# Down-projection schedule: all four down products of a unit grouped in one place, one PSUM bank per tile, with stores and rescales moved to match

A Trainium2 kernel in raw Bass, reviewed for correctness before it was run.

## The reference

~~~python
import numpy as np
import jax
import jax.numpy as jnp
def _softmax(x, axis=-1):
    return jax.nn.softmax(x, axis=axis)
def _gelu(x):
    return jax.nn.gelu(x, approximate=True)
def _silu(x):
    return jax.nn.silu(x)
def _sigmoid(x):
    return jax.nn.sigmoid(x)
def _layernorm(x, axis=-1, eps=1e-05):
    m = jnp.mean(x, axis=axis, keepdims=True)
    v = jnp.var(x, axis=axis, keepdims=True)
    return (x - m) / jnp.sqrt(v + eps)
def _scatter_add(tgt, idx, src, axis=0):
    return tgt.at[idx].add(src)
def _segment_sum(src, seg, n):
    return jax.ops.segment_sum(src, seg, n)
kernel_name = 'mk_cond_seq_d1_seqx_r4_389f8b'
def setup_inputs(seed: int=0):
    np.random.seed(seed)
    _w = jnp.asarray
    def _rec_inputs():
        import jax
        import jax.numpy as jnp
        _rk = jax.random.key(seed)
        x = -0.0003929 + 0.9999 * jax.random.normal(jax.random.fold_in(_rk, 1), (32, 256, 256), jnp.float32)
        _lenS = 256 - jax.random.randint(jax.random.fold_in(_rk, 7), (32,), 0, max(1, 256 // 4) + 1, jnp.int32)
        _lenS2 = 256 - jax.random.randint(jax.random.fold_in(_rk, 8), (32,), 0, max(1, 256 // 4) + 1, jnp.int32)
        cond_256 = -0.0209273 + 1.04763 * jax.random.normal(jax.random.fold_in(_rk, 11), (32, 64), jnp.float32)
        return (x, cond_256)
    x, cond_256 = _rec_inputs()
    def _L0_cond_setup():
        import jax, jax.numpy as jnp
        import numpy as np
        EPS = 1e-06
        def act_quant(x):
            scale = 127.0 / jnp.clip(jnp.max(jnp.abs(x), axis=-1, keepdims=True), 1e-05, None)
            return jnp.clip(jnp.round(x * scale), -128.0, 127.0) / scale
        def weight_quant(w):
            scale = 1.0 / jnp.clip(jnp.mean(jnp.abs(w)), 1e-05, None)
            return jnp.clip(jnp.round(w * scale), -1.0, 1.0) / scale
        key = jax.random.key(seed)
        k0, k1, k2, k3, k4 = jax.random.split(key, 5)
        B, S, D, FF, C = (4, 1024, 256, 1024, 64)
        return {'x': jax.random.normal(k0, (B, S, D), jnp.float32), 'cond': jax.random.normal(k1, (B, C), jnp.float32), 'norm_w': jax.random.normal(k2, (D, C), jnp.float32) * 0.02, 'up_w': jax.random.normal(k3, (2 * FF, D), jnp.float32) * 0.02, 'down_w': jax.random.normal(k4, (D, FF), jnp.float32) * 0.02}
    _L0_cond_all = _L0_cond_setup()
    _L0_cond_in = {k: v for k, v in _L0_cond_all.items() if k in ('norm_w', 'up_w', 'down_w')}
    del _L0_cond_all
    return {'x': x, 'cond_256': cond_256, 'L0_cond_norm_w': _L0_cond_in['norm_w'], 'L0_cond_up_w': _L0_cond_in['up_w'], 'L0_cond_down_w': _L0_cond_in['down_w']}
def reference(x, cond_256, L0_cond_norm_w, L0_cond_up_w, L0_cond_down_w):
    import jax
    import jax.numpy as jnp
    def _L0_cond_ref(x, cond, norm_w, up_w, down_w):
        import jax, jax.numpy as jnp
        import numpy as np
        EPS = 1e-06
        def act_quant(x):
            scale = 127.0 / jnp.clip(jnp.max(jnp.abs(x), axis=-1, keepdims=True), 1e-05, None)
            return jnp.clip(jnp.round(x * scale), -128.0, 127.0) / scale
        def weight_quant(w):
            scale = 1.0 / jnp.clip(jnp.mean(jnp.abs(w)), 1e-05, None)
            return jnp.clip(jnp.round(w * scale), -1.0, 1.0) / scale
        scale = cond @ norm_w.T + 1.0
        ms = jnp.mean(x * x, axis=-1, keepdims=True)
        h = x * (scale[:, None, :] * jax.lax.rsqrt(ms + EPS))
        u = h @ up_w.T
        val, gate = jnp.split(u, 2, axis=-1)
        h = val * jax.nn.gelu(gate, approximate=False)
        hq = h + jax.lax.stop_gradient(act_quant(h) - h)
        wq = down_w + jax.lax.stop_gradient(weight_quant(down_w) - down_w)
        y = hq @ wq.T
        return y + x
    x = _L0_cond_ref(x, cond_256, L0_cond_norm_w, L0_cond_up_w, L0_cond_down_w)
    return x
_drawn_inputs = setup_inputs
def setup_inputs(seed=0):
    import zlib
    import numpy as np
    out = dict(_drawn_inputs(seed))
    spreads = {}
    factors = {'cond_256': 8.0, 'L0_cond_norm_w': 8.0}
    for name, (base, spread) in spreads.items():
        noise = np.random.default_rng([zlib.crc32(name.encode()), seed]).standard_normal(out[name].shape)
        drawn = base * np.exp(spread * noise) if base else spread * noise
        out[name] = jnp.asarray(drawn.astype(out[name].dtype))
    for name, factor in factors.items():
        out[name] = (out[name] * factor).astype(out[name].dtype)
    return out
~~~

## The kernel before

This version passed the check below.

~~~python
from contextlib import ExitStack
import concourse.bass as bass
from concourse import mybir
P = 128
def build(nc, x, x_t, cond_norm, up_w_t, down_w_t, out):
    fp32, fp32r, bf16, i16 = mybir.dt.float32, mybir.dt.float32r, mybir.dt.bfloat16, mybir.dt.int16
    ALU, ACT, AX = mybir.AluOpType, mybir.ActivationFunctionType, mybir.AxisListType
    B, _, _, D = x.shape
    D = x.shape[3]
    TPB = x.shape[2]
    C = cond_norm.shape[0] // 2
    KD = D // P
    NP = up_w_t.shape[0]
    W = up_w_t.shape[4]
    FF = NP * W
    KF = FF // P
    TILES = B * TPB
    UNIT = 4
    UNITS = TILES // UNIT
    RMS_EPS = 1e-6
    CLIP = 1e-5
    ROUND = 1.5 * 2.0 ** 23
    ctx = ExitStack()
    with ctx:
        def sb(name, shape, dt):
            return ctx.enter_context(nc.sbuf_tensor(name, shape, dt))
        def ps(name, shape, dt):
            return ctx.enter_context(nc.psum_tensor(name, shape, dt))
        def sem(name):
            return ctx.enter_context(nc.semaphore(name))
        up_raw = sb("up_raw", [P, NP * 2, KD, W], fp32)
        up_hi = sb("up_hi", [P, NP * 2, KD, W], fp32r)
        up_lo = sb("up_lo", [P, NP * 2, KD, W], fp32r)
        down_raw = sb("down_raw", [P, KF, D], fp32)
        down_tmp = sb("down_tmp", [P, KF, D], fp32)
        down_t = sb("down_t", [P, KF, D], bf16)
        cond_norm_sb = sb("cond_norm_sb", [KD * C, B + P], fp32)
        scale_t = sb("scale_t", [P, KD, B], fp32)
        ones = sb("ones", [P, P], fp32)
        ident = sb("ident", [P, P], bf16)
        minus_half = sb("minus_half", [P, 1], fp32)
        rms_eps = sb("rms_eps", [P, 1], fp32)
        abs_sum = sb("abs_sum", [P, 1], fp32)
        mean_abs = sb("mean_abs", [P, 1], fp32)
        down_scale = sb("down_scale", [P, 1], fp32)
        x_all = sb("x_all", [P, B, TPB, D], fp32)
        xt_in = [sb(f"xt_in{i}", [P, KD, TPB, P], fp32) for i in range(2)]
        scaled = [sb(f"scaled{i}", [P, KD, P], fp32) for i in range(2)]
        a_hi = [sb(f"a_hi{i}", [P, KD, P], fp32r) for i in range(UNIT)]
        a_lo = [sb(f"a_lo{i}", [P, KD, P], fp32r) for i in range(UNIT)]
        squares = [sb(f"squares{i}", [P, D], fp32) for i in range(2)]
        mean_sq = sb("mean_sq", [P, UNIT], fp32)
        mean_sq_eps = sb("mean_sq_eps", [P, UNIT], fp32)
        rstd = sb("rstd", [P, UNIT], fp32)
        gelu = [sb(f"gelu{i}", [P, W], fp32) for i in range(NP)]
        h = [sb(f"h{i}", [P, FF], fp32) for i in range(2)]
        h_max = sb("h_max", [P, UNIT], fp32)
        last_max = sb("last_max", [P, 3], fp32)
        q_step = sb("q_step", [P, UNIT], fp32)
        q_scale = sb("q_scale", [P, UNIT], fp32)
        y_scale = sb("y_scale", [P, 2 * UNIT], fp32)
        q_rounded = [sb(f"q_rounded{i}", [P, FF], fp32) for i in range(2)]
        q = [sb(f"q{i}", [P, FF], bf16) for i in range(2)]
        q_t = [sb(f"q_t{i}", [P, KF, P], bf16) for i in range(2 * UNIT)]
        y_sb = [sb(f"y_sb{i}", [P, TPB, D], fp32) for i in range(4)]
        p_gate = [ps(f"p_gate{i}", [P, W], fp32) for i in range(NP)]
        p_val = [ps(f"p_val{i}", [P, W], fp32) for i in range(NP)]
        p_y = [ps(f"p_y{i}", [P, 512], fp32) for i in range(4)]
        scale_bank = [p_y[0], p_y[3]]
        filler = [nc.const_aps.tensor(1.0, (P, n), bf16) for n in (P, 256)]
        TAIL = TILES - UNIT - 3
        p_tail = [p_y[1], p_y[2], p_y[3], p_y[0], p_gate[0], p_val[0]]
        p_last = [p_gate[1][:, :].bitcast(bf16), p_val[1][:, :].bitcast(bf16)]
        HALF = FF // 2
        LAST_AT = TILES - 2
        COLS = D // 2
        last_bank = [p_y[1], p_y[2]]
        def y_bank(u, j):
            static = isinstance(u, int) and UNIT * u + j >= TAIL
            return p_tail[UNIT * u + j - TAIL] if static else p_y[j % 2]
        up_in = [sem(f"up_in{i}") for i in range(NP * 2 * KD)]
        down_in = sem("down_in")
        cond_norm_in = sem("cond_norm_in")
        xt_landed = [sem(f"xt_landed{i}") for i in range(2)]
        x_landed = [sem(f"x_landed{i}") for i in range(2)]
        stored = [sem(f"stored{i}") for i in range(4)]
        consts_ready = sem("consts_ready")
        ident_ready = sem("ident_ready")
        pool_step = sem("pool_step")
        dve_step = sem("dve_step")
        last_step = sem("last_step")
        last_rounded = sem("last_rounded")
        last_q = [sem(f"last_q{i}") for i in range(2)]
        last_qt = [sem(f"last_qt{i}") for i in range(2)]
        last_qt_ready = [sem(f"last_qt_ready{i}") for i in range(2)]
        scale_done = sem("scale_done")
        scale_ready = sem("scale_ready")
        up_hi_ready = sem("up_hi_ready")
        up_lo_ready = sem("up_lo_ready")
        abs_ready = sem("abs_ready")
        total_done = sem("total_done")
        ternary_step = sem("ternary_step")
        down_ready = sem("down_ready")
        y_scale_ready = sem("y_scale_ready")
        first_a_ready = sem("first_a_ready")
        a_ready = sem("a_ready")
        a_hi_ready = sem("a_hi_ready")
        second_a_hi_ready = sem("second_a_hi_ready")
        squares_done = sem("squares_done")
        rstd_ready = sem("rstd_ready")
        gate_done = sem("gate_done")
        val_done = sem("val_done")
        gelu_done = sem("gelu_done")
        h_done = sem("h_done")
        q_rounded_ready = sem("q_rounded_ready")
        q_ready = sem("q_ready")
        qt_landed = [sem(f"qt_landed{i}") for i in range(2 * UNIT)]
        y_done = sem("y_done")
        y_ready = sem("y_ready")
        def slot(u, j):
            return (j + UNIT, 1) if isinstance(u, int) and u == UNITS - 1 else (j, u + 1)
        def downs_at(j, first, last):
            if first or j % TPB:
                return 0
            return TPB if not last else int(j == 0)
        def early(t, c):
            return t + TPB * c
        def y_slot(u, i):
            return i + 2 if isinstance(u, int) and u == UNITS - 1 else i
        def units(eng, body, last=None):
            body(0, True)
            with eng.Fori(1, UNITS) as u:
                body(u, False)
        block = ctx.enter_context(nc.Block())
        @block.sync
        def _(sp):
            def load_xt(u, i):
                sp.dma_start(xt_in[i][:, :, :, :].rearrange("p k j q -> p (k j q)"),
                             x_t[bass.ds(2 * u + i, 1)].rearrange("b p k j q -> p (b k j q)")).then_inc(xt_landed[i], 16)
            def load_x(u, i):
                b = 2 * u + i
                sp.dma_start(x_all[:, bass.ds(b, 1), :, :],
                             x[bass.ds(b, 1)].rearrange("b p j d -> p b j d")).then_inc(x_landed[i], 16)
            def store(u, i):
                b = 2 * u + i
                n = y_slot(u, i)
                sp.wait_ge(y_ready, UNIT * u + TPB * i + TPB)
                sp.dma_start(out[bass.ds(b, 1)].rearrange("b p j d -> p b j d"),
                             y_sb[n][:, :, :].rearrange("p (b j) d -> p b j d", b=1)).then_inc(stored[n], 16)
            tiles = sp.alloc_register("tiles")
            def transpose(u, j):
                count = UNIT * u + j + 1
                if not isinstance(u, int):
                    sp.reg_mov(tiles, count)
                    count = tiles
                sp.wait_ge(q_ready, 1)
                sp.wait_ge(q_ready, count)
                n, _ = slot(u, j)
                sp.dma_start_transpose(q_t[n][:, :, :], q[j % 2][:, :]).then_inc(qt_landed[n], 16)
            def load_up(c, k):
                sp.dma_start(up_raw[:, c, k, :], up_w_t[c // 2, c % 2, :, k, :]).then_inc(up_in[c * KD + k], 16)
            sp.dma_start(cond_norm_sb[:, :], cond_norm).then_inc(cond_norm_in, 16)
            load_xt(0, 0)
            load_up(0, 1)
            load_up(1, 0)
            load_up(1, 1)
            load_x(0, 0)
            for c in (2, 3):
                for k in range(KD):
                    load_up(c, k)
            load_xt(0, 1)
            sp.dma_start(down_raw[:, :, :], down_w_t).then_inc(down_in, 16)
            load_x(0, 1)
            sp.wait_ge(first_a_ready, KD * TPB)
            load_xt(1, 0)
            sp.wait_ge(squares_done, TPB)
            load_x(1, 0)
            def unit(u, first, last):
                for j in range(UNIT):
                    i = j // TPB
                    if j >= 1:
                        transpose(u, j - 1)
                    elif not first:
                        transpose(u - 1, UNIT - 1)
                    if j % TPB == 0 and not first and not last:
                        store(u - 1, i)
                    if j % TPB == TPB - 1 and not last and not (first and j == 1):
                        sp.wait_ge(a_ready, UNIT * u + j - 1)
                        sp.wait_ge(squares_done, UNIT * u + j)
                        load_xt(u + 1, i)
                        load_x(u + 1, i)
            unit(0, True, False)
            with sp.Fori(1, UNITS - 1) as u:
                unit(u, False, False)
            unit(UNITS - 1, False, True)
            store(UNITS - 2, 0)
            store(UNITS - 2, 1)
            store(UNITS - 1, 0)
            sp.wait_ge(y_ready, TILES - 1)
            sp.dma_start(out[B - 1, :, 0, :], y_sb[3][:, 0, :]).then_inc(stored[3], 16)
            sp.wait_ge(y_ready, TILES + 1)
            sp.dma_start(out[B - 1, :, 1, COLS:D], y_sb[3][:, 1, COLS:D]).then_inc(stored[3], 16)
            for i in range(2):
                sp.wait_ge(stored[i], 16 * UNITS)
            sp.wait_ge(stored[2], 16)
            sp.wait_ge(stored[3], 16 * 3)
        @block.gpsimd
        def _(pool):
            pool.memset(ones[:, :], 1.0).then_inc(consts_ready, 1)
            pool.memset(minus_half[:, :], -0.5).then_inc(pool_step, 1)
            pool.memset(rms_eps[:, :], RMS_EPS).then_inc(pool_step, 1)
            pool.memset(ident[:, :], 0.0).then_inc(pool_step, 1)
            pool.wait_ge(pool_step, 3)
            pool.affine_select(out=ident[:, :], in_=ident[:, :], compare_op=ALU.not_equal, fill=1.0, base=0,
                               pattern=[[-1, P]], channel_multiplier=1).then_inc(ident_ready, 1)
            pool.wait_ge(scale_ready, KD)
            BEFORE, PER_TILE = 3 + 2, 3
            def mean(t, j):
                pool.wait_ge(squares_done, t + 1)
                pool.tensor_tensor(mean_sq_eps[:, j:j + 1], mean_sq[:, j:j + 1], rms_eps[:, :],
                                   ALU.add).then_inc(pool_step, 1)
            def root(j, step):
                pool.wait_ge(pool_step, step)
                pool.tensor_tensor(rstd[:, j:j + 1], mean_sq_eps[:, j:j + 1], minus_half[:, :],
                                   ALU.pow).then_inc(rstd_ready, 1)
            def product(u, j):
                i, half = j // TPB, j % TPB
                scale = scale_t[:, :, bass.ds(2 * u + i, 1)].to_broadcast([P, KD, P])
                pool.tensor_tensor(scaled[j % 2][:, :, :], xt_in[i][:, :, half, :], scale,
                                   ALU.mult).then_inc(pool_step, 1)
                pool.tensor_tensor(a_hi[j][:, :, :], xt_in[i][:, :, half, :], scale,
                                   ALU.mult).then_inc(pool_step, 1)
            def low_part(j, step):
                pool.wait_ge(pool_step, step)
                pool.tensor_tensor(a_lo[j][:, :, :], scaled[j % 2][:, :, :], a_hi[j][:, :, :].bitcast(fp32),
                                   ALU.subtract).then_inc(a_ready, 1)
            mean(0, 0)
            root(0, 4)
            mean(1, 1)
            root(1, 5)
            for j in range(TPB, UNIT):
                if j % TPB == 0:
                    pool.wait_ge(xt_landed[j // TPB], 16)
                product(0, j)
                low_part(j, BEFORE + PER_TILE * (j - 2) + 2)
                mean(j, j)
                root(j, BEFORE + PER_TILE * (j - 2) + 3)
            with pool.Fori(1, UNITS) as u:
                for j in range(UNIT):
                    t = UNIT * u + j
                    step = BEFORE + PER_TILE * (t - 2)
                    if j % TPB == 0:
                        pool.wait_ge(xt_landed[j // TPB], 16 * (u + 1))
                    pool.wait_ge(val_done, NP * (t - 2))
                    mean(t, j)
                    product(u, j)
                    low_part(j, step + 3)
                    root(j, step + 3)
        @block.scalar
        def _(act):
            def square(u, j, first=False):
                if not (first and j < 2):
                    act.wait_ge(squares_done, UNIT * u + j - 1)
                i = j // TPB
                if j % TPB == 0:
                    act.wait_ge(x_landed[i], 16 * (u + 1))
                b = 2 * u + i
                act.activation(squares[j % 2][:, :], x_all[:, bass.ds(b, 1), j % TPB, :].rearrange("p b d -> p (b d)"), ACT.Square,
                               scale=D ** -0.5, accum_out=mean_sq[:, j:j + 1]).then_inc(squares_done, 1)
            def integers(u, j, first):
                t = UNIT * u + j
                act.wait_ge(q_rounded_ready, t + 1)
                if not (first and j < 2):
                    before = (u, j - 2) if j >= 2 else (u - 1, j - 2 + UNIT)
                    n, count = slot(*before)
                    act.wait_ge(qt_landed[n], 16 * count)
                act.activation(q[j % 2][:, :], q_rounded[j % 2][:, :], ACT.Copy, bias=-ROUND).then_inc(q_ready, 1)
            def high_part(c, k):
                act.wait_ge(up_in[c * KD + k], 16)
                act.activation(up_hi[:, c, k, :], up_raw[:, c, k, :], ACT.Copy).then_inc(up_hi_ready, 1)
            def early_gelu(t, c):
                n = early(t, c)
                act.wait_ge(rstd_ready, t + 1)
                act.wait_ge(gate_done, n + 1)
                if c:
                    act.wait_ge(h_done, n - 1)
                act.activation(gelu[t][:, :], p_gate[t][:, :], ACT.Gelu,
                               scale=rstd[:, t:t + 1]).then_inc(gelu_done, 1)
            act.wait_ge(consts_ready, 1)
            act.dma_start(up_raw[:, 0, 0, :], up_w_t[0, 0, :, 0, :]).then_inc(up_in[0], 16)
            act.preload_act_table(ACT.Gelu)
            high_part(0, 0)
            act.wait_ge(xt_landed[0], 16)
            for k in range(KD):
                act.wait_ge(scale_ready, k + 1)
                act.activation(a_hi[1][:, k, :], xt_in[0][:, k, 1, :], ACT.Copy,
                               scale=scale_t[:, k, 0:1]).then_inc(second_a_hi_ready, 1)
            high_part(0, 1)
            for k in range(KD):
                high_part(1, k)
            square(0, 0, True)
            square(0, 1, True)
            high_part(2, 0)
            early_gelu(0, 0)
            high_part(2, 1)
            high_part(3, 0)
            high_part(3, 1)
            early_gelu(1, 0)
            early_gelu(0, 1)
            act.wait_ge(down_in, 16)
            act.activation(down_tmp[:, :, :], down_raw[:, :, :], ACT.Abs, accum_out=abs_sum[:, :]).then_inc(abs_ready, 1)
            square(0, 2)
            early_gelu(1, 1)
            integers(0, 0, True)
            square(0, 3)
            def unit(u, first, last=False):
                for j in range(TPB if first else 0, UNIT):
                    t = UNIT * u + j
                    act.wait_ge(rstd_ready, t + 1)
                    for c in range(NP):
                        act.wait_ge(gate_done, NP * t + c + 1)
                        act.wait_ge(h_done, NP * (t - 1) + c + 1)
                        act.activation(gelu[c][:, :], p_gate[c][:, :], ACT.Gelu,
                                       scale=rstd[:, j:j + 1]).then_inc(gelu_done, 1)
                        if c == 0 and j >= 1:
                            integers(u, j - 1, first)
                        elif c == 0:
                            integers(u - 1, UNIT - 1, False)
                    if j + 2 < UNIT:
                        square(u, j + 2)
                    elif not last:
                        square(u + 1, j + 2 - UNIT)
                    if first and j == TPB:
                        act.wait_ge(ternary_step, 4)
                        act.activation(down_t[:, :, :], down_tmp[:, :, :], ACT.Copy, bias=-ROUND).then_inc(down_ready, 1)
            unit(0, True)
            with act.Fori(1, UNITS - 1) as u:
                unit(u, False)
            unit(UNITS - 1, False, last=True)
            act.wait_ge(last_rounded, 1)
            n, count = slot(UNITS - 1, UNIT - 3)
            act.wait_ge(qt_landed[n], 16 * count)
            act.activation(q[1][:, 0:HALF], q_rounded[1][:, 0:HALF], ACT.Copy, bias=-ROUND).then_inc(last_q[0], 1)
            act.wait_ge(last_qt[0], 1)
            act.activation(q_t[-1][:, 0:KF // 2, :], p_last[0][:, 0:HALF].rearrange("p (k t) -> p k t", t=P),
                           ACT.Copy).then_inc(last_qt_ready[0], 1)
            act.wait_ge(y_ready, TILES)
            act.dma_start(out[B - 1, :, 1, 0:COLS], y_sb[3][:, 1, 0:COLS]).then_inc(stored[3], 16)
        @block.vector
        def _(dve):
            for i in range(2):
                dve.sem_inc(stored[i], 16)
            for k in range(KD):
                dve.wait_ge(scale_done, k + 1)
                nc.vector.tensor_scalar(scale_t[:, k, :], scale_bank[k][:, 0:B], 1.0, None,
                                        ALU.add).then_inc(scale_ready, 1)
            dve.wait_ge(xt_landed[0], 16)
            for k in range(KD):
                dve.wait_ge(scale_ready, k + 1)
                nc.vector.tensor_scalar(a_hi[0][:, k, :], xt_in[0][:, k, 0, :], scale_t[:, k, 0:1], None,
                                        ALU.mult).then_inc(a_hi_ready, 1)
            def x_low_part(t):
                for k in range(KD):
                    dve.wait_ge(second_a_hi_ready if t else a_hi_ready, k + 1)
                    nc.vector.scalar_tensor_tensor(a_lo[t][:, k, :], xt_in[0][:, k, t, :], scale_t[:, k, 0:1],
                                                   a_hi[t][:, k, :].bitcast(fp32),
                                                   op0=ALU.mult, op1=ALU.subtract).then_inc(first_a_ready, 1)
            def low_part(c, k):
                dve.wait_ge(up_hi_ready, c * KD + k + 1)
                nc.vector.tensor_tensor(up_lo[:, c, k, :], up_raw[:, c, k, :], up_hi[:, c, k, :].bitcast(fp32),
                                        ALU.subtract).then_inc(up_lo_ready, 1)
            def early_h(t, c):
                n = early(t, c)
                dve.wait_ge(rstd_ready, t + 1)
                dve.wait_ge(val_done, n + 1)
                dve.wait_ge(gelu_done, n + 1)
                nc.vector.scalar_tensor_tensor(h[t][:, c * W:(c + 1) * W], p_val[t][:, :], rstd[:, t:t + 1],
                                               gelu[t][:, :], op0=ALU.mult, op1=ALU.mult).then_inc(h_done, 1)
            def ternary(stage):
                if stage == 0:
                    dve.wait_ge(total_done, 1)
                    nc.vector.tensor_scalar(mean_abs[:, :], p_y[1][:, 0:1], 1.0 / (FF * D), CLIP,
                                            ALU.mult, ALU.max).then_inc(ternary_step, 1)
                    dve.wait_ge(ternary_step, 1)
                    nc.vector.reciprocal(down_scale[:, :], mean_abs[:, :]).then_inc(ternary_step, 1)
                    dve.wait_ge(ternary_step, 2)
                    nc.vector.tensor_scalar(down_tmp[:, :, :], down_raw[:, :, :], down_scale[:, 0:1], ROUND,
                                            ALU.mult, ALU.add).then_inc(ternary_step, 1)
                if stage == 1:
                    dve.wait_ge(ternary_step, 3)
                    nc.vector.tensor_scalar(down_tmp[:, :, :], down_tmp[:, :, :], ROUND + 1.0, ROUND - 1.0,
                                            ALU.min, ALU.max).then_inc(ternary_step, 1)
            PER_TILE = 3
            def finish(u, j):
                i, half = j // TPB, j % TPB
                t = UNIT * u + j
                dve.wait_ge(y_done, t + 1)
                dve.wait_ge(y_scale_ready, t + 1)
                n, m = y_slot(u, i), slot(u, j)[0]
                if half == 0 and n == i:
                    dve.wait_ge(stored[i], 16 * (u + 1))
                nc.vector.scalar_tensor_tensor(y_sb[n][:, half, :], y_bank(u, j)[:, 0:D], y_scale[:, m:m + 1],
                                               x_all[:, bass.ds(2 * u + i, 1), half, :].rearrange("p b d -> p (b d)"),
                                               op0=ALU.mult, op1=ALU.add).then_inc(y_ready, 1)
            def last_quantised(t, s):
                j = t % UNIT
                dve.wait_ge(h_done, NP * (t + 1))
                nc.vector.tensor_reduce(last_max[:, 2:3], h[s][:, HALF:FF], axis=AX.X, op=ALU.max,
                                        apply_absolute_value=True).then_inc(last_step, 1)
                dve.wait_ge(last_step, 3)
                nc.vector.tensor_scalar(q_step[:, j:j + 1], last_max[:, 2:3], last_max[:, 1:2], 1.0 / 127.0,
                                        ALU.max, ALU.mult).then_inc(last_step, 1)
                dve.wait_ge(last_step, 4)
                nc.vector.reciprocal(q_scale[:, j:j + 1], q_step[:, j:j + 1]).then_inc(last_step, 1)
                finish(TAIL // UNIT, TAIL % UNIT)
                dve.wait_ge(q_ready, t - 1)
                dve.wait_ge(last_step, 5)
                for half, done in ((0, last_rounded), (1, last_step)):
                    cols = slice(half * HALF, (half + 1) * HALF)
                    nc.vector.tensor_scalar(q_rounded[s][:, cols], h[s][:, cols], q_scale[:, j:j + 1], ROUND,
                                            ALU.mult, ALU.add).then_inc(done, 1)
                m = slot(t // UNIT, j)[0]
                nc.vector.tensor_scalar(y_scale[:, m:m + 1], q_step[:, j:j + 1], mean_abs[:, 0:1], None,
                                        ALU.mult).then_inc(y_scale_ready, 1)
                n, count = slot(t // UNIT, j - 2)
                dve.wait_ge(qt_landed[n], 16 * count)
                dve.wait_ge(last_step, 6)
                nc.vector.tensor_scalar(q[s][:, HALF:FF], q_rounded[s][:, HALF:FF], ROUND, None,
                                        ALU.subtract).then_inc(last_q[1], 1)
            def quantised(u, j, t):
                s = j % 2
                step = PER_TILE * t
                is_early = isinstance(u, int) and u == 0 and j < TPB
                if is_early:
                    dve.wait_ge(h_done, early(j, NP - 1) + 1)
                else:
                    dve.wait_ge(h_done, NP * (t + 1))
                nc.vector.tensor_reduce(h_max[:, j:j + 1], h[s][:, :], axis=AX.X, op=ALU.max,
                                        apply_absolute_value=True).then_inc(dve_step, 1)
                dve.wait_ge(dve_step, step + 1)
                nc.vector.tensor_scalar(q_step[:, j:j + 1], h_max[:, j:j + 1], CLIP, 1.0 / 127.0,
                                        ALU.max, ALU.mult).then_inc(dve_step, 1)
                dve.wait_ge(dve_step, step + 2)
                nc.vector.reciprocal(q_scale[:, j:j + 1], q_step[:, j:j + 1]).then_inc(dve_step, 1)
                if not is_early:
                    dve.wait_ge(q_ready, t - 1)
                dve.wait_ge(dve_step, step + 3)
                nc.vector.tensor_scalar(q_rounded[s][:, :], h[s][:, :], q_scale[:, j:j + 1], ROUND,
                                        ALU.mult, ALU.add).then_inc(q_rounded_ready, 1)
            def rescale(u, j):
                m = slot(u, j)[0]
                nc.vector.tensor_scalar(y_scale[:, m:m + 1], q_step[:, j:j + 1], mean_abs[:, 0:1], None,
                                        ALU.mult).then_inc(y_scale_ready, 1)
            x_low_part(0)
            low_part(0, 0)
            x_low_part(1)
            low_part(0, 1)
            for k in range(KD):
                low_part(1, k)
            low_part(2, 0)
            low_part(2, 1)
            low_part(3, 0)
            early_h(0, 0)
            low_part(3, 1)
            early_h(1, 0)
            early_h(0, 1)
            quantised(0, 0, 0)
            early_h(1, 1)
            quantised(0, 1, 1)
            def unit(u, first, last=False):
                for j in range(TPB if first else 0, UNIT):
                    t, s = UNIT * u + j, j % 2
                    dve.wait_ge(rstd_ready, t + 1)
                    for c in range(NP):
                        dve.wait_ge(val_done, NP * t + c + 1)
                        dve.wait_ge(gelu_done, NP * t + c + 1)
                        nc.vector.scalar_tensor_tensor(h[s][:, c * W:(c + 1) * W], p_val[c][:, :],
                                                       rstd[:, j:j + 1], gelu[c][:, :],
                                                       op0=ALU.mult, op1=ALU.mult).then_inc(h_done, 1)
                        if first and j == TPB:
                            ternary(c)
                        if first and j == TPB and c == 0:
                            for done in range(TPB):
                                rescale(0, done)
                        if last and j == UNIT - 1 and c == 0:
                            dve.wait_ge(h_done, NP * t + 1)
                            nc.vector.tensor_reduce(last_max[:, 0:1], h[s][:, 0:HALF], axis=AX.X, op=ALU.max,
                                                    apply_absolute_value=True).then_inc(last_step, 1)
                            dve.wait_ge(last_step, 1)
                            nc.vector.tensor_scalar(last_max[:, 1:2], last_max[:, 0:1], CLIP, None,
                                                    ALU.max).then_inc(last_step, 1)
                        if downs_at(j, first, last) > c:
                            finish(u - 1, j + c)
                    if last and j == UNIT - 1:
                        last_quantised(t, s)
                        break
                    quantised(u, j, t)
                    rescale(u, j)
            unit(0, True)
            with dve.Fori(1, UNITS - 1) as u:
                unit(u, False)
            unit(UNITS - 1, False, last=True)
            for t in range(TAIL + 1, TILES - 1):
                finish(t // UNIT, t % UNIT)
                if t == TAIL + 2:
                    dve.wait_ge(last_qt[1], 1)
                    nc.vector.tensor_copy(q_t[-1][:, KF // 2:KF, :],
                                          p_last[1][:, 0:HALF].rearrange("p (k t) -> p k t", t=P)
                                          ).then_inc(last_qt_ready[1], 1)
            dve.wait_ge(y_scale_ready, TILES)
            for half in range(2):
                dve.wait_ge(y_done, TILES + half)
                cols = slice(half * COLS, (half + 1) * COLS)
                nc.vector.scalar_tensor_tensor(y_sb[3][:, 1, cols], last_bank[half][:, 0:COLS], y_scale[:, 7:8],
                                               x_all[:, B - 1, 1, cols], op0=ALU.mult,
                                               op1=ALU.add).then_inc(y_ready, 1)
        @block.tensor
        def _(pe):
            def keep_busy(times):
                for _ in range(times):
                    nc.tensor.matmul(p_y[2][:, 0:256], filler[0], filler[1], start=True, stop=True)
            keep_busy(13)
            pe.wait_ge(cond_norm_in, 16)
            for k in range(KD):
                rows = slice(k * C, (k + 1) * C)
                nc.tensor.matmul(scale_bank[k][:, 0:B], cond_norm_sb[rows, B:B + P], cond_norm_sb[rows, 0:B],
                                 start=True, stop=True).then_inc(scale_done, 1)
            keep_busy(6)
            def first_product(t, which, k):
                bank = (p_gate, p_val)[which][t]
                pe.wait_ge(up_hi_ready, which * KD + k + 1)
                pe.wait_ge(second_a_hi_ready if t else a_hi_ready, k + 1)
                nc.tensor.matmul(bank[:, :], a_hi[t][:, k, :], up_hi[:, which, k, :], start=(k == 0), stop=False)
            def x_low_product(t, which, k):
                bank = (p_gate, p_val)[which][t]
                pe.wait_ge(first_a_ready, t * KD + k + 1)
                nc.tensor.matmul(bank[:, :], a_lo[t][:, k, :], up_hi[:, which, k, :], start=False, stop=False)
            def weight_low_product(t, which, k):
                bank, done = ((p_gate, gate_done), (p_val, val_done))[which]
                pe.wait_ge(up_lo_ready, which * KD + k + 1)
                product = nc.tensor.matmul(bank[t][:, :], a_hi[t][:, k, :], up_lo[:, which, k, :],
                                           start=False, stop=(k == KD - 1))
                if k == KD - 1:
                    product.then_inc(done, 1)
            def first_gate():
                first_product(0, 0, 0)
                first_product(1, 0, 0)
                x_low_product(0, 0, 0)
                first_product(0, 0, 1)
                first_product(1, 0, 1)
                x_low_product(0, 0, 1)
                weight_low_product(0, 0, 0)
                weight_low_product(1, 0, 0)
                x_low_product(1, 0, 0)
                x_low_product(1, 0, 1)
                weight_low_product(0, 0, 1)
                weight_low_product(1, 0, 1)
            def first_val():
                for k in range(KD):
                    for t in range(TPB):
                        first_product(t, 1, k)
                    for t in range(TPB):
                        x_low_product(t, 1, k)
                    for t in range(TPB):
                        weight_low_product(t, 1, k)
            def second_block(t):
                n = early(t, 1)
                for which, bank, done, read in ((0, p_gate[t], gate_done, gelu_done), (1, p_val[t], val_done, h_done)):
                    col = 2 + which
                    pe.wait_ge(read, n - 1)
                    for k in range(KD):
                        if t == 0:
                            pe.wait_ge(up_hi_ready, col * KD + k + 1)
                        nc.tensor.matmul(bank[:, :], a_hi[t][:, k, :], up_hi[:, col, k, :], start=(k == 0), stop=False)
                        nc.tensor.matmul(bank[:, :], a_lo[t][:, k, :], up_hi[:, col, k, :], start=False, stop=False)
                    for k in range(KD):
                        if t == 0:
                            pe.wait_ge(up_lo_ready, col * KD + k + 1)
                        last = nc.tensor.matmul(bank[:, :], a_hi[t][:, k, :], up_lo[:, col, k, :],
                                                start=False, stop=(k == KD - 1))
                    last.then_inc(done, 1)
            def up(u, j, c):
                t = UNIT * u + j
                if c == 0:
                    pe.wait_ge(a_ready, t - 1)
                for which, bank, done, read in ((0, p_gate[c], gate_done, gelu_done), (1, p_val[c], val_done, h_done)):
                    col = 2 * c + which
                    pe.wait_ge(read, NP * (t - 1) + c + 1)
                    products = [(a_lo[j], up_hi), (a_hi[j], up_lo), (a_hi[j], up_hi)]
                    for n, (a, w) in enumerate(products):
                        for k in range(KD):
                            last = nc.tensor.matmul(bank[:, :], a[:, k, :], w[:, col, k, :],
                                                    start=(n == 0 and k == 0),
                                                    stop=(n == len(products) - 1 and k == KD - 1))
                    last.then_inc(done, 1)
            def down(u, j):
                t = UNIT * u + j
                n, count = slot(u, j)
                pe.wait_ge(qt_landed[n], 16 * count)
                bank = y_bank(u, j)
                if bank in p_gate:
                    pe.wait_ge(gelu_done, NP * (TILES - 1) + p_gate.index(bank) + 1)
                elif bank in p_val:
                    pe.wait_ge(h_done, NP * (TILES - 1) + p_val.index(bank) + 1)
                elif isinstance(u, int) and t >= TAIL and bank is p_y[0]:
                    pe.wait_ge(y_ready, TAIL)
                for k in range(KF):
                    last = nc.tensor.matmul(bank[:, 0:D], q_t[n][:, k, :], down_t[:, k, :],
                                            start=(k == 0), stop=(k == KF - 1))
                last.then_inc(y_done, 1)
            def last_down():
                for half in range(2):
                    pe.wait_ge(y_ready, TAIL + 1 + half)
                    for k in range(KF):
                        if half == 0 and k % (KF // 2) == 0:
                            pe.wait_ge(last_qt_ready[k // (KF // 2)], 1)
                        last = nc.tensor.matmul(last_bank[half][:, 0:COLS], q_t[-1][:, k, :],
                                                down_t[:, k, half * COLS:(half + 1) * COLS],
                                                start=(k == 0), stop=(k == KF - 1))
                    last.then_inc(y_done, 1)
            def unit(u, first, last=False):
                for j in range(TPB if first else 0, UNIT):
                    up(u, j, 0)
                    for n in range(downs_at(j, first, last)):
                        down(u - 1, j + n)
                    if first and j == TPB:
                        pe.wait_ge(consts_ready, 1)
                        pe.wait_ge(abs_ready, 1)
                        nc.tensor.matmul(p_y[1][:, 0:1], ones[:, :], abs_sum[:, :], start=True,
                                         stop=True).then_inc(total_done, 1)
                    up(u, j, 1)
            first_gate()
            first_val()
            for t in range(TPB):
                second_block(t)
            unit(0, True)
            pe.wait_ge(down_ready, 1)
            with pe.Fori(1, UNITS - 1) as u:
                unit(u, False)
            unit(UNITS - 1, False, last=True)
            for t in range(TAIL, TILES):
                if t == LAST_AT:
                    pe.wait_ge(ident_ready, 1)
                    for half in range(2):
                        pe.wait_ge(last_q[half], 1)
                        for k in range(KF // 2):
                            col = half * HALF + k * P
                            last = nc.tensor.transpose(p_last[half][:, k * P:(k + 1) * P], q[1][:, col:col + P],
                                                       ident[:, :])
                        last.then_inc(last_qt[half], 1)
                if t < TILES - 1:
                    down(t // UNIT, t % UNIT)
            last_down()
def kernel(x, cond_256, L0_cond_norm_w, L0_cond_up_w, L0_cond_down_w):
    import numpy as np
    import concourse.bacc as bacc
    from concourse.bass_utils import run_bass_kernel_spmd
    B, S, D = x.shape
    KD, TPB = D // P, S // P
    FF = L0_cond_down_w.shape[1]
    W = 512
    tokens = np.ascontiguousarray(x).reshape(B, P, TPB, D)
    laid = {
        "x": tokens,
        "x_t": np.ascontiguousarray(tokens.reshape(B, P, TPB, KD, P).transpose(0, 4, 3, 2, 1)),
        "cond_norm": np.ascontiguousarray(np.concatenate(
            [np.concatenate([np.asarray(cond_256).T, np.asarray(L0_cond_norm_w).T[:, k * P:(k + 1) * P]], axis=1)
             for k in range(KD)], axis=0)),
        "up_w_t": np.ascontiguousarray(
            np.asarray(L0_cond_up_w).reshape(2, FF // W, W, KD, P)[::-1].transpose(1, 0, 4, 3, 2)),
        "down_w_t": np.ascontiguousarray(np.asarray(L0_cond_down_w).reshape(D, FF // P, P).transpose(2, 1, 0)),
    }
    nc = bacc.Bacc("TRN2", target_bir_lowering=False, num_devices=1)
    args = [nc.dram_tensor(name, a.shape, mybir.dt.from_np(a.dtype), kind="ExternalInput").ap()
            for name, a in laid.items()]
    out = nc.dram_tensor("out", (B, P, TPB, D), mybir.dt.float32, kind="ExternalOutput").ap()
    build(nc, *args, out)
    r = run_bass_kernel_spmd(nc, [laid], core_ids=[0])
    return r.results[0]["out"].reshape(B, S, D)
~~~

## The change

The kernel pipelines a gated MLP with an int8-style quantised down projection in units of four tiles. This version runs all four down products of the previous unit together, after the first half of tile 1's up projection, giving each its own bank `p_y[0..3]` instead of alternating two. The Vector engine drains two of them after each half of tile 1, and both stores follow at tile 2. One extra wait on the transpose queue protects the transposed slot that is now read later, and the first tile's output scale is computed after the old one has been used.

~~~diff
--- before.py
+++ after.py
@@ -76,9 +76,9 @@
         COLS = D // 2
         last_bank = [p_y[1], p_y[2]]
         def y_bank(u, j):
             static = isinstance(u, int) and UNIT * u + j >= TAIL
-            return p_tail[UNIT * u + j - TAIL] if static else p_y[j % 2]
+            return p_tail[UNIT * u + j - TAIL] if static else p_y[j]
         up_in = [sem(f"up_in{i}") for i in range(NP * 2 * KD)]
         down_in = sem("down_in")
         cond_norm_in = sem("cond_norm_in")
         xt_landed = [sem(f"xt_landed{i}") for i in range(2)]
@@ -119,11 +119,11 @@
         y_ready = sem("y_ready")
         def slot(u, j):
             return (j + UNIT, 1) if isinstance(u, int) and u == UNITS - 1 else (j, u + 1)
         def downs_at(j, first, last):
-            if first or j % TPB:
+            if first:
                 return 0
-            return TPB if not last else int(j == 0)
+            return int(j == 0) if last else UNIT * int(j == 1)
         def early(t, c):
             return t + TPB * c
         def y_slot(u, i):
             return i + 2 if isinstance(u, int) and u == UNITS - 1 else i
@@ -155,8 +155,10 @@
                     count = tiles
                 sp.wait_ge(q_ready, 1)
                 sp.wait_ge(q_ready, count)
                 n, _ = slot(u, j)
+                if j == 0 and n == 0 and not (isinstance(u, int) and u == 0):
+                    sp.wait_ge(y_done, UNIT * u - UNIT + 1)
                 sp.dma_start_transpose(q_t[n][:, :, :], q[j % 2][:, :]).then_inc(qt_landed[n], 16)
             def load_up(c, k):
                 sp.dma_start(up_raw[:, c, k, :], up_w_t[c // 2, c % 2, :, k, :]).then_inc(up_in[c * KD + k], 16)
             sp.dma_start(cond_norm_sb[:, :], cond_norm).then_inc(cond_norm_in, 16)
@@ -181,10 +183,11 @@
                     if j >= 1:
                         transpose(u, j - 1)
                     elif not first:
                         transpose(u - 1, UNIT - 1)
-                    if j % TPB == 0 and not first and not last:
-                        store(u - 1, i)
+                    if j == TPB and not first and not last:
+                        for half in range(2):
+                            store(u - 1, half)
                     if j % TPB == TPB - 1 and not last and not (first and j == 1):
                         sp.wait_ge(a_ready, UNIT * u + j - 1)
                         sp.wait_ge(squares_done, UNIT * u + j)
                         load_xt(u + 1, i)
@@ -488,15 +491,18 @@
                                                     apply_absolute_value=True).then_inc(last_step, 1)
                             dve.wait_ge(last_step, 1)
                             nc.vector.tensor_scalar(last_max[:, 1:2], last_max[:, 0:1], CLIP, None,
                                                     ALU.max).then_inc(last_step, 1)
-                        if downs_at(j, first, last) > c:
-                            finish(u - 1, j + c)
+                        for n in range(TPB * c, min(TPB * c + TPB, downs_at(j, first, last))):
+                            finish(u - 1, n)
+                        if j == 1 and c == 0 and not first:
+                            rescale(u, 0)
                     if last and j == UNIT - 1:
                         last_quantised(t, s)
                         break
                     quantised(u, j, t)
-                    rescale(u, j)
+                    if j > 0:
+                        rescale(u, j)
             unit(0, True)
             with dve.Fori(1, UNITS - 1) as u:
                 unit(u, False)
             unit(UNITS - 1, False, last=True)
@@ -621,9 +627,9 @@
             def unit(u, first, last=False):
                 for j in range(TPB if first else 0, UNIT):
                     up(u, j, 0)
                     for n in range(downs_at(j, first, last)):
-                        down(u - 1, j + n)
+                        down(u - 1, n)
                     if first and j == TPB:
                         pe.wait_ge(consts_ready, 1)
                         pe.wait_ge(abs_ready, 1)
                         nc.tensor.matmul(p_y[1][:, 0:1], ones[:, :], abs_sum[:, :], start=True,
~~~

## The check

The check is the build for the chip, then a run in the instruction-level simulator with its race detector on. The run must end, and the outputs must be finite and agree with the reference within bounds. The ways it can end:

A. it passes
B. a data race: two accesses to the same memory (SBUF, PSUM or DRAM) that nothing orders, a PSUM bank conflict among them
C. a semaphore race: a wait that different increments can meet, or an increment or clear that is not ordered with a wait and can change what the wait sees
D. deadlock or hang: instructions wait on each other for ever, whether the build finds the cycle, the simulator stops, or the run times out
E. NaN or inf turns up in an output or on the way
F. wrong values: finite, but they differ from the reference by more than the check allows
G. a read of memory that was never written or still holds another tile's data, or an access out of bounds
H. the build refuses the kernel: no space, an operand or instruction that the hardware rules do not allow, or a check of the builder such as low-precision accumulation
I. the chip stops the program with an error

## The review, before the run

Sizes: TPB=2, KD=2, NP=2, KF=8, UNIT=4, UNITS=16, TILES=64, TAIL=57 (unit 14, tile 1).

**q_t reuse.** `down(u-1, 0)` now runs after `up(u, 1, 0)`, so the old chain through `gate_done` no longer protects `q_t[0]` from `transpose(u, 0)`.
- The new `sp.wait_ge(y_done, UNIT * u - UNIT + 1)` asks for 4(u-1)+1 completed downs, which is exactly `down(u-1, 0)`.
- Slots 1 to 3 still hold. `transpose(u, 1)` needs `integers(u, 1)`, which follows the gelu of `up(u, 2, 0)`. PE issues that product after all four downs.
- Unit 15 writes slots 4 to 7, so skipping the wait there is right. Unit 0 has no earlier reader.

**p_y banks.** `down(u-1, j)` overwrites `p_y[j]`, last read by `finish(u-2, j)` in DVE unit u-1, tile 1. `up(u, 1, 0)` first waits for `h_done` of tile (u, 0), which DVE issues later.
- Startup uses are long finished: scales in `p_y[0]` and `p_y[3]`, the total in `p_y[1]`, filler in `p_y[2]`.
- `y_bank(14, 0)` is tile 56, below TAIL, so it is `p_y[0]`. Tail tiles 57 to 59 take `p_y[1..3]`, drained in DVE unit 14. Tile 60 waits for `y_ready >= 57`.
- PE and DVE therefore never meet in one bank.

**Deadlock.** PE stops at `down(u-1, 3)` until `transpose(u-1, 3)`, which SP issues at tile 0 of unit u. That needs `integers(u-1, 3)`, which ACT runs after gelu(u, 0, 0); neither needs the downs.
- `transpose(u, 0)` comes after it on SP and of the downs needs only `down(u-1, 0)`.
- DVE's `finish(u-1, 0..1)` comes before its wait for `up(u, 1, 1)`. PE's four downs need none of DVE's `finish(u-1, ...)`, since each has its own bank. No cycle.

**Stores and y_sb.** `finish(u-1, 0)` and `finish(u-1, 2)` wait for `stored >= 16*u`: the initial 16 plus stores 0 to u-2, the last issued in SP unit u-1, tile 2. The stores in unit u need `y_ready` 4u-2 and 4u. Both counts are reached before `quantised(u, 1)`, which `transpose(u, 1)` already awaited. The final counts are unchanged: 16 + 15·16 = 256 for slots 0 and 1.

**y_scale.** `rescale(u, 0)` would overwrite column 0 before `finish(u-1, 0)` if left in place, so it moves after the first two finishes.
- `y_scale_ready` is 4u when unit u starts, enough for all four finishes of u-1.
- Unit 0 still rescales tiles 0 and 1 beside the ternary step. Unit 15 rescales into columns 4 to 7, and `if j > 0` prevents a double count.
- `q_step[:, 0:1]` is ordered by `dve.wait_ge(dve_step, step + 2)` and not rewritten until unit u+1.

**Least trusted place.** `finish(u-1, 0)` reads `y_scale[:, 0:1]`. One finish later, `rescale(u, 0)` writes it on the same engine with no semaphore wait on the read. Previously, `dve_step` waits lay between them. This is write-after-read on an in-order queue, with the column read as a pointer scalar. The Trainium skill's VectorE page measures same-engine read-after-write as unsafe, not this direction. A strict detector could object; the values would still be right.

**Other checks.**
- `range(TPB * c, min(...))` gives 0,1 then 2,3 in the loop, only 0 at tile 0 of unit 15, and nothing in unit 0.
- The new symbolic wait has the same form as existing ones, such as `UNIT * u + j - 1`. It directly precedes a transpose DMA, where the code otherwise uses the `tiles` register, so a small build risk remains.
- Shapes, dtypes and arithmetic are untouched. Every PSUM region is started with `start=True` before it is read.

Chances: A 75%, B 12%, C 2%, D 3%, E 1%, F 2%, G 1%, H 3%, I 1%.

Forecast: A.

## The result

The version failed with a data race.

~~~text
RaceCondition: Single-core race (core 0)
WRITE(y_scale) without proper synchronization with prior op READ(y_scale) which is DVE instruction #56, but this WRITE is only synchronized with DVE instructions through #53.
Prior Instruction I-789 : DVE TensorScalarPtr out=[dt.float32@y_sb0_set:[[512, 128], [1, 256]]] in=[dt.float32@p_y0_set:[[512, 128], [1, 256]], dt.float32@y_scale_set:[[8, 128], [1, 1]], dt.float32@x_all_set:R[DVE_tmp_796][[16384, 128], [1, 256]]] op0=AluOpType.mult reverse0=False op1=AluOpType.add reverse1=False apply_transpose=False is_tensor_scalar_addr=False is_scalar_tensor_tensor=True is_tensor_tensor_scan=False negate_second_output=False  update:S[y_ready]++1
Current Instruction I-809 : DVE TensorScalarPtr out=[dt.float32@y_scale_set:[[8, 128], [1, 1]]] in=[dt.float32@q_step_set:[[4, 128], [1, 1]], dt.float32@mean_abs_set:[[1, 128], [1, 1]]] op0=AluOpType.mult reverse0=False op1=AluOpType.bypass reverse1=False apply_transpose=False is_tensor_scalar_addr=False is_scalar_tensor_tensor=False is_tensor_tensor_scan=False negate_second_output=False  update:S[y_scale_ready]++1
~~~

## The repair

A later version passed the same check. Against the failing version:

~~~diff
--- before.py
+++ after.py
@@ -153,11 +153,11 @@
                 if not isinstance(u, int):
                     sp.reg_mov(tiles, count)
                     count = tiles
+                if j == 0 and not isinstance(u, int):
+                    sp.wait_ge(y_done, UNIT * u - UNIT + 1)
                 sp.wait_ge(q_ready, 1)
                 sp.wait_ge(q_ready, count)
                 n, _ = slot(u, j)
-                if j == 0 and n == 0 and not (isinstance(u, int) and u == 0):
-                    sp.wait_ge(y_done, UNIT * u - UNIT + 1)
                 sp.dma_start_transpose(q_t[n][:, :, :], q[j % 2][:, :]).then_inc(qt_landed[n], 16)
             def load_up(c, k):
                 sp.dma_start(up_raw[:, c, k, :], up_w_t[c // 2, c % 2, :, k, :]).then_inc(up_in[c * KD + k], 16)
@@ -494,12 +494,12 @@
                                                     ALU.max).then_inc(last_step, 1)
                         for n in range(TPB * c, min(TPB * c + TPB, downs_at(j, first, last))):
                             finish(u - 1, n)
-                        if j == 1 and c == 0 and not first:
-                            rescale(u, 0)
                     if last and j == UNIT - 1:
                         last_quantised(t, s)
                         break
                     quantised(u, j, t)
+                    if j == 1:
+                        rescale(u, 0)
                     if j > 0:
                         rescale(u, j)
             unit(0, True)
~~~

## Which parts matter

Each of these was run through the same check:

- the repair without its part at lines 159 to 160 (from `if j == 0 and n == 0 and not (isinstance(u, int) and u == 0):`) of the failing version: passed the check
- only the part of the repair at lines 497 to 498 (from `if j == 1 and c == 0 and not first:`) of the failing version: deadlocked ("DeadlockException: Deadlock detected! / simulate(): machine quiescent with 18 timeline(s) still parked — deadlock: /   core 0 I-131: parked on SemWait { wait: SyncWait { sync_type: semaphore, id: 150, ant_name: Some("q_ready"), wait_mode: sem_ge_reg, wait_value: None, wait_reg: Some("SP_tiles") }, receive_overhead_ns: 0 }")
- the repair without its part at lines 156 to 156 (from `sp.wait_ge(q_ready, 1)`) of the failing version: failed with a data race ("RaceCondition: Single-core race (core 0) / WRITE(q_t0) without proper synchronization with prior op READ(q_t0) which is PE instruction #155, but this WRITE is only synchronized with PE instructions through #148. The current op is SDMA packets on HWDGE queue of SP (qSPDynamicHW) engines 0,1,2,3,4,5,6,7,8,9,10,11,12,13,14,15 (#21 on engine 0). / Prior Instruction I-1275 :  PE Matmult wait:S[qt_landed0]>=R[PE_tmp_1272] out=[dt.float32@p_y0_set:[[512, 128], [1, 256]]] in=[dt.bfloat16@down_t_set:[[2048, 128], [1, 256]], dt.bfloat16@q_t0_set:[[1024, 128], [1, ")
- the repair without its part at lines 503 to 503 (from `if j > 0:`) of the failing version: deadlocked ("DeadlockException: Deadlock detected! / simulate(): machine quiescent with 18 timeline(s) still parked — deadlock: /   core 0 I-131: parked on SemWait { wait: SyncWait { sync_type: semaphore, id: 150, ant_name: Some("q_ready"), wait_mode: sem_ge_reg, wait_value: None, wait_reg: Some("SP_tiles") }, receive_overhead_ns: 0 }")
- only the part of the repair at lines 156 to 156 (from `sp.wait_ge(q_ready, 1)`) of the failing version: failed with a data race, as before
- only the part of the repair at lines 159 to 160 (from `if j == 0 and n == 0 and not (isinstance(u, int) and u == 0):`) of the failing version: failed with a data race, as before

## Why

**The fault.** In the failing version DVE runs this inside tile 1 of each unit of the loop (units 1 to 14):

- `finish(u - 1, n)` for n = 0 and 1. With u a loop variable, `slot(u, j)` gives `(j, u + 1)`, so `finish(u-1, 0)` reads `y_scale[:, 0:1]` as its scalar operand.
- `if j == 1 and c == 0 and not first:` then `rescale(u, 0)`, which writes the same `y_scale[:, 0:1]`.

Between that read and that write DVE waits only for `y_done` and `y_scale_ready`, in `finish(u-1, 1)`. The `y_scale_ready` count is an old one, and `y_done` comes from PE, which has seen no recent enough DVE work. The read increments `y_ready`, and DVE never waits on `y_ready` itself. Only queue position orders the two, and the detector does not accept that.

**The numbers fit.** Count DVE compute instructions from 1, leaving out the two `sem_inc` calls. The prologue has 28, and unit 0 has 13 at tile 2 and 7 at tile 3, which makes 48. In trip u = 1:

- tile 0: two `h` products are #49 and #50; `quantised` is #51 to #54, with the reciprocal at #53.
- tile 1: the first `h` product is #55, `finish(0, 0)` is #56, `finish(0, 1)` is #57 and `rescale(1, 0)` is #58.

The tool names the read as #56, with operands `p_y0` and `y_sb0`, and says the write is ordered only through #53. That is the last DVE operation covered by a wait: `dve.wait_ge(dve_step, step + 3)` before `q_rounded` covers the reciprocal.

In the kernel before the change, `finish(u-1, 0)` ran in tile 0, and the waits of `quantised(u, 0)` stood between it and `rescale(u, 0)`.

**The repair.** Two parts act together. One deletes the early `rescale(u, 0)`; the other adds `if j == 1:` and `rescale(u, 0)` after `quantised(u, j, t)`. In trip 1 the write becomes #65, and `quantised(1, 1)` has waited for its reciprocal, #63, which is past the read at #56. This is real ordering by semaphore, not a silenced check.

The deletion does not work alone: the run with only the deletion deadlocked, and so did the repair without the insertion. By count, `y_scale_ready` is 4 after unit 0 and 7 after unit 1 when tile 0 is skipped. In unit 2, tile 1, DVE reaches `finish(1, 3)`, which needs 8. The next increment is `rescale(2, 1)`, later in DVE's own order, so DVE stops. The SP wait on `q_ready` in the message fits this, although the message does not name the trip.

**The moved wait.** The `y_done` wait goes from just before the transpose to before the `q_ready` waits. Its condition selects the same transposes: tile 0 with u a loop variable. With both waits present the check passed. With neither, it failed on `q_t0`, so the wait is needed, but the failing version already had it. Adding the new copy alone, or deleting the old one alone, still ended in a data race, as before. By the code, the two rescale parts with the wait in its old place should be enough (not run).

**Not settled.** The tool stopped at this race, so no run shows that the old wait position passes by itself. The insertion without the deletion was also not run; by the code it leaves the early write, and so the race, in place.

## On a chip

Probably only the checker objects. By the Trainium skill's TensorE page DVE is a strict FIFO, and by the code a whole `finish` of 256 columns stands between the read and the write. The skill's VectorE page measures stale data for same-engine read-after-write only, so nothing shown measures this write-after-read direction and harm is not strictly excluded.

## The review in hindsight

The review named the exact pair: `finish(u-1, 0)` reads `y_scale[:, 0:1]`, and `rescale(u, 0)` writes it with no semaphore wait on the read. It even noted that `dve_step` waits used to lie between them. It then gave B only 12% and chose A.

The step that went wrong is the weight given to "This is write-after-read on an in-order queue", followed by "A strict detector could object; the values would still be right." It judged, without checking, that queue order would most likely satisfy the race detector. The check includes that detector, so correct values do not close the question.

The kernel itself showed the standard. `squares` is written by ACT and read by nobody, yet `square` begins with `act.wait_ge(squares_done, UNIT * u + j - 1)`, a wait on ACT's own earlier write to the same buffer. A same-engine hazard with no reader is guarded by a semaphore. Counting DVE instructions back from `rescale(u, 0)` would then have shown the last covered operation to be the reciprocal in `quantised(u, 0)`, three before the read.

## What to carry to other kernels

When a change moves a read next to a later write of the same bytes on one compute engine, look for the semaphore wait that covers the read; in this check, position in the queue is not ordering. Find the last same-engine compute instruction whose increment has been waited for, directly or through another engine, and see whether it lies at or after the read. When moving the write to repair this, keep its increment count: the runs that dropped the early `rescale(u, 0)` without putting it back deadlocked.
